# Rebalancing the residual products between the vector and Pool engines, double-buffering the x split, moving its stores to the scalar queue, and reordering the per-pair refills

A Trainium2 kernel in raw Bass, reviewed for correctness before it was run.

## The reference

~~~python
import numpy as np
import jax
import jax.numpy as jnp
def _softmax(x, axis=-1):
    return jax.nn.softmax(x, axis=axis)
def _gelu(x):
    return jax.nn.gelu(x, approximate=True)
def _silu(x):
    return jax.nn.silu(x)
def _sigmoid(x):
    return jax.nn.sigmoid(x)
def _layernorm(x, axis=-1, eps=1e-05):
    m = jnp.mean(x, axis=axis, keepdims=True)
    v = jnp.var(x, axis=axis, keepdims=True)
    return (x - m) / jnp.sqrt(v + eps)
def _scatter_add(tgt, idx, src, axis=0):
    return tgt.at[idx].add(src)
def _segment_sum(src, seg, n):
    return jax.ops.segment_sum(src, seg, n)
kernel_name = 'mk_rec_standalone_d1_rec_r8_f6c60e'
def setup_inputs(seed: int=0):
    np.random.seed(seed)
    _w = jnp.asarray
    def _rec_inputs():
        import jax
        import jax.numpy as jnp
        _rk = jax.random.key(seed)
        r_x = -0.000520686 + 1.00062 * jax.random.normal(jax.random.fold_in(_rk, 1), (512, 32, 32), jnp.float32)
        return r_x
    r_x = _rec_inputs()
    def _L0_rec_setup():
        import jax, jax.numpy as jnp
        import numpy as np
        def _cin(x, Ws, bs):
            B, F, D = x.shape
            h = x
            directs = []
            n_layers = len(Ws)
            for i, (W, b) in enumerate(zip(Ws, bs)):
                O = W.shape[0]
                H = h.shape[1]
                z = jnp.einsum('bhd,bmd,ohm->bod', h, x, W.reshape(O, H, F))
                z = jax.nn.relu(z + b[None, :, None])
                if i < n_layers - 1:
                    half = O // 2
                    h, direct = (z[:, :half, :], z[:, half:, :])
                else:
                    direct = z
                directs.append(direct)
            out = jnp.concatenate(directs, axis=1)
            return jnp.sum(out, axis=-1)
        key = jax.random.key(seed)
        ks = jax.random.split(key, 4)
        B, F, D = (256, 32, 32)
        x = jax.random.normal(ks[0], (B, F, D), dtype=jnp.float32)
        W0 = jax.random.normal(ks[1], (128, 32 * F), dtype=jnp.float32) * 0.05
        W1 = jax.random.normal(ks[2], (128, 64 * F), dtype=jnp.float32) * 0.05
        W2 = jax.random.normal(ks[3], (1, 64 * F), dtype=jnp.float32) * 0.05
        return {'x': x, 'W0': W0, 'b0': jnp.zeros((128,), jnp.float32), 'W1': W1, 'b1': jnp.zeros((128,), jnp.float32), 'W2': W2, 'b2': jnp.zeros((1,), jnp.float32)}
    _L0_rec_all = _L0_rec_setup()
    _L0_rec_in = {k: v for k, v in _L0_rec_all.items() if k in ('W0', 'b0', 'W1', 'b1', 'W2', 'b2')}
    del _L0_rec_all
    return {'r_x': r_x, 'L0_rec_W0': _L0_rec_in['W0'], 'L0_rec_b0': _L0_rec_in['b0'], 'L0_rec_W1': _L0_rec_in['W1'], 'L0_rec_b1': _L0_rec_in['b1'], 'L0_rec_W2': _L0_rec_in['W2'], 'L0_rec_b2': _L0_rec_in['b2']}
def reference(r_x, L0_rec_W0, L0_rec_b0, L0_rec_W1, L0_rec_b1, L0_rec_W2, L0_rec_b2):
    import jax
    import jax.numpy as jnp
    def _L0_rec_ref(x, W0, b0, W1, b1, W2, b2):
        import jax, jax.numpy as jnp
        import numpy as np
        def _cin(x, Ws, bs):
            B, F, D = x.shape
            h = x
            directs = []
            n_layers = len(Ws)
            for i, (W, b) in enumerate(zip(Ws, bs)):
                O = W.shape[0]
                H = h.shape[1]
                z = jnp.einsum('bhd,bmd,ohm->bod', h, x, W.reshape(O, H, F))
                z = jax.nn.relu(z + b[None, :, None])
                if i < n_layers - 1:
                    half = O // 2
                    h, direct = (z[:, :half, :], z[:, half:, :])
                else:
                    direct = z
                directs.append(direct)
            out = jnp.concatenate(directs, axis=1)
            return jnp.sum(out, axis=-1)
        return _cin(x, (W0, W1, W2), (b0, b1, b2))
    y = _L0_rec_ref(r_x, L0_rec_W0, L0_rec_b0, L0_rec_W1, L0_rec_b1, L0_rec_W2, L0_rec_b2)
    return y
_drawn_inputs = setup_inputs
def setup_inputs(seed=0):
    import zlib
    import numpy as np
    out = dict(_drawn_inputs(seed))
    spreads = {'L0_rec_b0': (0.0, 0.1), 'L0_rec_b1': (0.0, 0.1)}
    factors = {}
    for name, (base, spread) in spreads.items():
        noise = np.random.default_rng([zlib.crc32(name.encode()), seed]).standard_normal(out[name].shape)
        drawn = base * np.exp(spread * noise) if base else spread * noise
        out[name] = jnp.asarray(drawn.astype(out[name].dtype))
    for name, factor in factors.items():
        out[name] = (out[name] * factor).astype(out[name].dtype)
    return out
~~~

## The kernel before

This version passed the check below.

~~~python
from contextlib import ExitStack
import concourse.bass as bass
from concourse import mybir
F32 = mybir.dt.float32
F32R = mybir.dt.float32r
BF16 = mybir.dt.bfloat16
ALU = mybir.AluOpType
ACT = mybir.ActivationFunctionType
AX_X = mybir.AxisListType.X
P = 128
FIELDS = 32
D = 32
CHUNK = 512
PAIR = 2 * CHUNK
HALF = 64
T0 = 5
T1 = 16
SLOTS = T0 + T1
SYM_ROWS = 16 * FIELDS + FIELDS // 2
PARTS = 3
RING = 7
AHEAD = 4
GROUP = 4
LO_ON_VECTOR = (4, 6, 8, 10, 12, 14, 16, 18)
LO_LAG = 2
B_PAIR = PAIR // D
LAYER2_TILE = 3
BLOCKS = PAIR // P
Q = PAIR // 4
STACKED = T0 - 1
PARTS_AT = {T0 + 5 * g + 2 * step: (step, g + 1) for g in range(3) for step in range(PARTS)}
CUTS = {T0 + 5 * g + 2 * step + 1: (step, g + 1) for g in range(3) for step in range(PARTS - 1)}
def count_lo(k, on_vector, first=0):
    return sum((s in LO_ON_VECTOR) == on_vector for s in range(first, k + 1))
class Slot:
    def __init__(self, i, k, last=False):
        first = T0 if last else 0
        self.k, self.i = k, i
        self.layer1 = k >= T0
        self.pair = i if self.layer1 else i + 1
        self.tile = k - T0 if self.layer1 else k
        self.before = T0 + SLOTS * i + (k - first)
        self.done = self.before + 1
        self.ring = (T0 + (SLOTS * i if last else 0) + k - first) % RING
        if self.layer1 and self.tile < 2:
            self.spread_free = None if isinstance(i, int) and i == 0 else self.before - 1 - (T0 - first)
        else:
            self.spread_free = self.before - 1
        self.on_vector = k in LO_ON_VECTOR
        self.stacked = k == STACKED
        self.lo = (count_lo(T0 - 1, self.on_vector) + count_lo(SLOTS - 1, self.on_vector) * i
                   + count_lo(k, self.on_vector, first))
class FirstSlot(Slot):
    def __init__(self, k):
        self.k, self.layer1, self.pair, self.tile = k, False, 0, k
        self.before, self.done = k, k + 1
        self.ring = k % RING
        self.on_vector = k in LO_ON_VECTOR
        self.stacked = k == STACKED
        self.lo = count_lo(k, self.on_vector)
def cin_kernel(nc, x, x_wrapped, x_cols, w0_straight, w0_mirrored, b0, w1, b1, w2, b2, sel, ident, pick_b, out):
    n_cols = x.shape[1]
    pairs = n_cols // PAIR
    last = pairs - 1
    q_cols = n_cols // 4
    group_cols = GROUP * Q
    samples = n_cols // D
    with ExitStack() as ctx:
        def sb(name, shape, dt=F32):
            return ctx.enter_context(nc.sbuf_tensor(name, shape, dt))
        def psum(name, shape):
            return ctx.enter_context(nc.psum_tensor(name, shape, F32))
        def sem(name):
            return ctx.enter_context(nc.semaphore(name))
        w0a = sb("w0a", [P, T0, P])
        w0b = sb("w0b", [P, T0, P])
        w1s = sb("w1s", [P, T1, P])
        w0_hi = sb("w0_hi", [P, T0, P], F32R)
        w0_lo = sb("w0_lo", [P, STACKED, P], F32R)
        w1_hi = sb("w1_hi", [P, T1, P], F32R)
        w1_lo = sb("w1_lo", [P, T1, P], F32R)
        w2s = sb("w2s", [HALF, FIELDS])
        b0s = sb("b0s", [P, 1])
        b1s = sb("b1s", [P, 1])
        b2s = sb("b2s", [P, 1])
        sels = sb("sels", [PARTS * FIELDS, T1, P], BF16)
        idents = sb("idents", [P, P])
        pick_bs = sb("pick_bs", [P, 4])
        xq = sb("xq", [P, group_cols])
        xq_parts = sb("xq_parts", [P, PARTS, group_cols], BF16)
        xp = sb("xp", [PARTS * FIELDS, PAIR], BF16)
        x4 = sb("x4", [P, PAIR])
        x_shifted = sb("x_shifted", [P, T0, PAIR])
        xt = sb("xt", [P, n_cols // P * FIELDS])
        prod = sb("prod", [P, RING, PAIR])
        hi = sb("hi", [P, RING, PAIR], F32R)
        lo = sb("lo", [P, RING, PAIR], F32R)
        h1 = sb("h1", [P, PAIR])
        h2 = sb("h2", [HALF, PAIR])
        direct = sb("direct", [P, PAIR])
        sums = sb("sums", [P, samples + B_PAIR])
        v = sb("v", [P, BLOCKS * FIELDS])
        z2_in = sb("z2_in", [P, BLOCKS * pairs])
        z2 = sb("z2", [P, BLOCKS * pairs])
        res = sb("res", [P, 4, P + 1])
        xe = psum("xe", [P, 2, 2, CHUNK])
        acc0 = psum("acc0", [P, 2, CHUNK])
        acc1 = psum("acc1", [P, 2, CHUNK])
        parts_dram = nc.dram_tensor("parts_scratch", (P, PARTS, q_cols), BF16, kind="Internal").ap()
        x_shifted_zeroed = sem("x_shifted_zeroed")
        w0_loaded = sem("w0_loaded")
        w1_loaded = sem("w1_loaded")
        small_loaded = sem("small_loaded")
        final_loaded = sem("final_loaded")
        w0_summed = sem("w0_summed")
        w_hi_ready = sem("w_hi_ready")
        w_lo_ready = sem("w_lo_ready")
        xq_loaded = sem("xq_loaded")
        part_ready = sem("part_ready")
        rest_ready = sem("rest_ready")
        parts_stored = sem("parts_stored")
        xp_loaded = sem("xp_loaded")
        layer0_loaded = sem("layer0_loaded")
        xt_loaded = sem("xt_loaded")
        xe_ready = sem("xe_ready")
        prod_ready = sem("prod_ready")
        hi_ready = sem("hi_ready")
        lo_vector_ready = sem("lo_vector_ready")
        lo_pool_ready = sem("lo_pool_ready")
        slot_done = sem("slot_done")
        h1_ready = sem("h1_ready")
        direct0_ready = sem("direct0_ready")
        direct1_ready = sem("direct1_ready")
        h2_ready = sem("h2_ready")
        direct_summed = sem("direct_summed")
        u_ready = sem("u_ready")
        v_ready = sem("v_ready")
        z2_summed = sem("z2_summed")
        z2_ready = sem("z2_ready")
        turned = sem("turned")
        z2_final = sem("z2_final")
        res_ready = sem("res_ready")
        stored = sem("stored")
        block = ctx.enter_context(nc.Block())
        x_q = x.rearrange("m (q j i) -> j m q i", j=4, i=Q)
        parts_q = parts_dram.rearrange("(j m) r n -> r m j n", j=4)
        n_groups = pairs // GROUP
        layer0_dmas = 4 + 4 + 3
        @block.sync
        def _(sp):
            def load_xq(g):
                if g:
                    sp.wait_ge(part_ready, PARTS * g)
                for j in range(4):
                    sp.dma_start(xq[j * FIELDS:(j + 1) * FIELDS, :].rearrange("p (q i) -> p q i", i=Q),
                                 x_q[j][:, g * GROUP:(g + 1) * GROUP, :]).then_inc(xq_loaded, 16)
            def store_parts(g):
                sp.wait_ge(part_ready, PARTS * (g + 1))
                sp.dma_start(parts_dram[:, :, g * group_cols:(g + 1) * group_cols], xq_parts[:, :, :]).then_inc(parts_stored, 16)
            def load_parts(q):
                for r in range(PARTS):
                    sp.dma_start(xp[r * FIELDS:(r + 1) * FIELDS, :].rearrange("p (j i) -> p j i", i=Q),
                                 parts_q[r][:, :, bass.ds(q * Q, Q)]).then_inc(xp_loaded, 16)
            def load_layer0(q):
                cols = bass.ds(q * PAIR, PAIR)
                for j in range(4):
                    rows = slice(j * FIELDS, (j + 1) * FIELDS)
                    sp.dma_start(x4[rows, :], x[:, cols]).then_inc(layer0_loaded, 16)
                    for_tiles = bass.AP(x_wrapped.tensor, j * n_cols, [[n_cols, FIELDS], [4 * n_cols, STACKED], [1, n_cols]])
                    sp.dma_start(x_shifted[rows, 0:STACKED, :], for_tiles[:, :, cols]).then_inc(layer0_loaded, 16)
                    if j < 3:
                        rest = slice(j * FIELDS, j * FIELDS + FIELDS // 2)
                        sp.dma_start(x_shifted[rest, STACKED, :], x[FIELDS // 2:, cols]).then_inc(layer0_loaded, 16)
            sp.wait_ge(x_shifted_zeroed, 1)
            load_layer0(0)
            sp.dma_start(w0a[:, :, :], w0_straight).then_inc(w0_loaded, 16)
            sp.dma_start(w0b[:, :, :], w0_mirrored).then_inc(w0_loaded, 16)
            load_xq(0)
            sp.dma_start(w1s[:, :, :], w1).then_inc(w1_loaded, 16)
            sp.dma_start(b0s[:, :], b0).then_inc(small_loaded, 16)
            sp.dma_start(b1s[:, :], b1).then_inc(small_loaded, 16)
            sp.dma_start(w2s[:, :], w2.rearrange("a (h m) -> (a h) m", m=FIELDS)).then_inc(small_loaded, 16)
            sp.dma_start(b2s[:, :], b2).then_inc(small_loaded, 16)
            sp.dma_start(sels[:, :, :], sel).then_inc(small_loaded, 16)
            store_parts(0)
            sp.wait_ge(parts_stored, 16)
            load_parts(0)
            sp.wait_ge(prod_ready, T0)
            load_layer0(1)
            for g in range(1, n_groups):
                load_xq(g)
                if g == 1:
                    sp.dma_start(xt[:, :], x_cols).then_inc(xt_loaded, 16)
                    sp.dma_start(idents[:, :], ident).then_inc(final_loaded, 16)
                    sp.dma_start(pick_bs[:, :], pick_b).then_inc(final_loaded, 16)
                store_parts(g)
            sp.wait_ge(parts_stored, 16 * n_groups)
            with sp.Fori(2, pairs) as q:
                sp.wait_ge(xe_ready, T1 * (q - 1))
                load_parts(q - 1)
                sp.wait_ge(prod_ready, T0 + SLOTS * (q - 2) + T0)
                load_layer0(q)
            sp.wait_ge(xe_ready, T1 * last)
            load_parts(last)
            sp.wait_ge(res_ready, 9)
            sp.dma_start(out.rearrange("(q r) c -> q r c", r=4), res[:, :, :]).then_inc(stored, 16)
            sp.wait_ge(stored, 16)
        @block.tensor
        def _(pe):
            def spread(slot):
                if slot.tile == 0:
                    pe.wait_ge(xp_loaded, 16 * PARTS * (slot.pair + 1))
                if slot.spread_free is not None:
                    pe.wait_ge(prod_ready, slot.spread_free)
                for c in range(2):
                    mm = pe.matmul(xe[:, slot.tile % 2, c, :], sels[:, slot.tile, :], xp[:, c * CHUNK:(c + 1) * CHUNK],
                                   start=True, stop=True)
                mm.then_inc(xe_ready, 1)
            def contract(slot, c):
                acc = acc1 if slot.layer1 else acc0
                w_hi, w_lo, tiles = (w1_hi, w1_lo, T1) if slot.layer1 else (w0_hi, w0_lo, T0)
                cols = slice(c * CHUNK, (c + 1) * CHUNK)
                if c == 0:
                    pe.wait_ge(hi_ready, slot.done)
                    if slot.stacked:
                        pe.wait_ge(lo_vector_ready if slot.on_vector else lo_pool_ready, slot.lo)
                first, final = slot.tile == 0, slot.tile == tiles - 1
                if slot.stacked:
                    mm = pe.matmul(acc[:, c, :], w_hi[:, slot.tile, :], hi[:, slot.ring, cols], start=False, stop=True)
                    if c == 1:
                        mm.then_inc(slot_done, 1)
                    return
                pe.matmul(acc[:, c, :], w_hi[:, slot.tile, :], hi[:, slot.ring, cols], start=first, stop=False)
                pe.matmul(acc[:, c, :], w_lo[:, slot.tile, :], hi[:, slot.ring, cols], start=False, stop=False)
                if c == 0:
                    pe.wait_ge(lo_vector_ready if slot.on_vector else lo_pool_ready, slot.lo)
                mm = pe.matmul(acc[:, c, :], w_hi[:, slot.tile, :], lo[:, slot.ring, cols], start=False, stop=final)
                if c == 1:
                    mm.then_inc(slot_done, 1)
            def layer2(i, place, free):
                pe.wait_ge(prod_ready, free)
                pe.wait_ge(h2_ready, i + 1)
                for a in range(BLOCKS):
                    mm = pe.matmul(xe[:, place, 0, a * FIELDS:(a + 1) * FIELDS], h2[:, a * P:(a + 1) * P], w2s[:, :],
                                   start=True, stop=True)
                mm.then_inc(u_ready, 1)
            def body(i, is_first=False, is_last=False, before_last=False):
                first_k = T0 if is_last else 0
                slots = [Slot(i, k, is_last) for k in range(first_k, SLOTS)]
                after = [] if is_last else [Slot(i + 1, k, before_last) for k in range(T0 if before_last else 0, SLOTS)]
                ahead = slots[AHEAD:] + after[:AHEAD]
                for n, slot in enumerate(slots):
                    if slot.k == 0:
                        pe.wait_ge(h1_ready, 2 * (i + 1))
                        pe.wait_ge(direct0_ready, i + 1)
                    if slot.k == T0 and not is_first:
                        pe.wait_ge(direct1_ready, i)
                        pe.wait_ge(h2_ready, i)
                    if n < len(ahead) and ahead[n].layer1:
                        if slot.layer1 and slot.tile == LAYER2_TILE + 1 and not is_first:
                            pe.wait_ge(v_ready, i)
                        spread(ahead[n])
                    for c in range(2):
                        contract(slot, c)
                    if slot.layer1 and slot.tile == LAYER2_TILE and not is_first:
                        layer2(i - 1, (slot.tile + 1 + AHEAD) % 2, slot.done + AHEAD - 1)
            pe.wait_ge(w_hi_ready, 1)
            pe.wait_ge(w_lo_ready, 2)
            opening = [FirstSlot(k) for k in range(T0)]
            for slot in opening:
                for c in range(2):
                    contract(slot, c)
            pe.wait_ge(w_hi_ready, 2)
            pe.wait_ge(w_lo_ready, 3)
            pe.wait_ge(small_loaded, 16 * 5)
            body(0, is_first=True)
            with pe.Fori(1, last - 1) as i:
                body(i)
            body(last - 1, before_last=True)
            body(last, is_last=True)
            layer2(last, 0, T0 + SLOTS * last + T1)
            pe.wait_ge(final_loaded, 32)
            pe.wait_ge(direct_summed, pairs + 1)
            for r in range(4):
                if r >= 2:
                    pe.wait_ge(res_ready, 2 * (r - 1))
                for half in range(2):
                    rows = slice(half * HALF, (half + 1) * HALF)
                    start = half * B_PAIR + r
                    mm = pe.transpose((acc0, acc1)[half][:, r % 2, 0:HALF],
                                      sums[rows, start:start + samples - 3:4], idents[rows, rows])
                mm.then_inc(turned, 1)
            pe.wait_ge(z2_ready, 1)
            pe.matmul(xe[:, 1, 0, 0:4], z2[:, :], pick_bs[:, :], start=True, stop=True).then_inc(z2_final, 1)
        @block.vector
        def _(dve):
            dve.memset(x_shifted[:, STACKED, :], 0.0).then_inc(x_shifted_zeroed, 1)
            def cut(step, g):
                dve.wait_ge(part_ready, PARTS * g + step + 1)
                dve.tensor_tensor(xq[:, :], xq[:, :], xq_parts[:, step, :], ALU.subtract).then_inc(rest_ready, 1)
            dve.wait_ge(w0_loaded, 32)
            dve.tensor_tensor(w0a[:, :, :], w0a[:, :, :], w0b[:, :, :], ALU.add).then_inc(w0_summed, 1)
            dve.wait_ge(w_hi_ready, 1)
            dve.tensor_tensor(w0_lo[:, :, :], w0a[:, 0:STACKED, :], w0_hi[:, 0:STACKED, :].bitcast(F32), ALU.subtract).then_inc(w_lo_ready, 1)
            mid = slice(FIELDS, 2 * FIELDS)
            dve.tensor_tensor(w0_hi[mid, STACKED, :], w0a[mid, STACKED, :], w0_hi[mid, STACKED, :].bitcast(F32),
                              ALU.subtract).then_inc(w_lo_ready, 1)
            def multiply(slot):
                if not isinstance(slot.done, int) or slot.done > RING:
                    dve.wait_ge(slot_done, slot.done - RING)
                if slot.layer1:
                    dve.wait_ge(xe_ready, T1 * slot.pair + slot.tile + 1)
                    spread = xe[:, slot.tile % 2, :, :].rearrange("p c n -> p (c n)")
                    dve.tensor_tensor(prod[:, slot.ring, :], spread, h1[:, :], ALU.mult).then_inc(prod_ready, 1)
                else:
                    dve.tensor_tensor(prod[:, slot.ring, :], x_shifted[:, slot.tile, :], x4[:, :],
                                      ALU.mult).then_inc(prod_ready, 1)
            def make_lo(slot):
                dve.wait_ge(hi_ready, slot.done)
                rows = slice(2 * FIELDS, 3 * FIELDS) if slot.stacked else slice(0, P)
                to = hi if slot.stacked else lo
                dve.tensor_tensor(to[rows, slot.ring, :], prod[rows, slot.ring, :], hi[rows, slot.ring, :].bitcast(F32),
                                  ALU.subtract).then_inc(lo_vector_ready, 1)
            def slots_of(slots, after):
                for n, slot in enumerate(slots):
                    multiply(slot)
                    if n >= LO_LAG and slots[n - LO_LAG].on_vector:
                        make_lo(slots[n - LO_LAG])
                    after(slot)
                for slot in slots[-LO_LAG:]:
                    if slot.on_vector:
                        make_lo(slot)
            def sum_direct(i, rows):
                dve.tensor_reduce(sums[rows, bass.ds(i * B_PAIR, B_PAIR)],
                                  direct[rows, :].rearrange("p (b d) -> p b d", d=D), AX_X, ALU.add).then_inc(direct_summed, 1)
            def layer2(i, place):
                dve.wait_ge(u_ready, i + 1)
                dve.tensor_tensor(v[:, :], xe[:, place, 0, 0:BLOCKS * FIELDS],
                                  xt[:, bass.ds(i * (BLOCKS * FIELDS), BLOCKS * FIELDS)], ALU.mult).then_inc(v_ready, 1)
                dve.wait_ge(v_ready, i + 1)
                dve.tensor_reduce(z2_in[:, bass.ds(i * BLOCKS, BLOCKS)], v[:, :].rearrange("p (a m) -> p a m", m=FIELDS),
                                  AX_X, ALU.add).then_inc(z2_summed, 1)
            def body(i, is_first=False, is_last=False):
                def after(slot):
                    if slot.k == T0 - 1:
                        dve.wait_ge(h1_ready, 2 * (i + 1))
                    if is_first and slot.k in CUTS:
                        cut(*CUTS[slot.k])
                    if slot.layer1 and slot.tile == LAYER2_TILE + AHEAD:
                        dve.wait_ge(direct0_ready, i + 1)
                        if not is_first:
                            dve.wait_ge(direct1_ready, i)
                        sum_direct(i, slice(0, HALF) if is_first else slice(0, P))
                        if not is_first:
                            layer2(i - 1, (slot.tile + 1) % 2)
                if is_last:
                    dve.wait_ge(h1_ready, 2 * (i + 1))
                else:
                    dve.wait_ge(layer0_loaded, 16 * layer0_dmas * (i + 2))
                slots_of([Slot(i, k, is_last) for k in range(T0 if is_last else 0, SLOTS)], after)
            dve.wait_ge(layer0_loaded, 16 * layer0_dmas)
            slots_of([FirstSlot(k) for k in range(T0)], lambda slot: None)
            cut(0, 0)
            dve.wait_ge(w_hi_ready, 2)
            dve.tensor_tensor(w1_lo[:, :, :], w1s[:, :, :], w1_hi[:, :, :].bitcast(F32), ALU.subtract).then_inc(w_lo_ready, 1)
            cut(1, 0)
            body(0, is_first=True)
            dve.wait_ge(xt_loaded, 16)
            with dve.Fori(1, last) as i:
                body(i)
            body(last, is_last=True)
            dve.wait_ge(direct1_ready, pairs)
            sum_direct(pairs, slice(HALF, P))
            layer2(last, 0)
            for r in range(4):
                dve.wait_ge(turned, r + 1)
                for half, acc in enumerate((acc0, acc1)):
                    dve.tensor_copy(res[:, r, half * HALF:(half + 1) * HALF], acc[:, r % 2, 0:HALF]).then_inc(res_ready, 1)
            dve.wait_ge(z2_final, 1)
            dve.tensor_copy(res[:, :, P:P + 1], xe[:, 1, 0, 0:4].rearrange("p (r a) -> p r a", a=1)).then_inc(res_ready, 1)
        @block.gpsimd
        def _(pool):
            def slots_of(slots):
                for slot in slots:
                    if not slot.on_vector:
                        pool.wait_ge(hi_ready, slot.done)
                        pool.tensor_tensor(lo[:, slot.ring, :], prod[:, slot.ring, :], hi[:, slot.ring, :].bitcast(F32),
                                           ALU.subtract).then_inc(lo_pool_ready, 1)
            slots_of([FirstSlot(k) for k in range(T0)])
            with pool.Fori(0, last) as i:
                slots_of([Slot(i, k) for k in range(SLOTS)])
            slots_of([Slot(last, k, True) for k in range(T0, SLOTS)])
        @block.scalar
        def _(act):
            def part(step, g):
                if step:
                    act.wait_ge(rest_ready, step + 2 * g)
                else:
                    act.wait_ge(xq_loaded, 64 * (g + 1))
                    if g:
                        act.wait_ge(parts_stored, 16 * g)
                act.activation(xq_parts[:, step, :], xq[:, :], ACT.Copy).then_inc(part_ready, 1)
            act.wait_ge(w0_summed, 1)
            act.activation(w0_hi[:, :, :], w0a[:, :, :], ACT.Copy).then_inc(w_hi_ready, 1)
            def make_hi(slot):
                act.wait_ge(prod_ready, slot.done)
                act.activation(hi[:, slot.ring, :], prod[:, slot.ring, :], ACT.Copy).then_inc(hi_ready, 1)
            def leave_layer0(i, done, is_first=False):
                act.wait_ge(slot_done, done)
                if not is_first:
                    act.wait_ge(prod_ready, T0 + SLOTS * i)
                for half in range(2):
                    act.activation(h1[half * HALF:(half + 1) * HALF, :],
                                   acc0[0:HALF, :, :].rearrange("p c n -> p (c n)"), ACT.Relu,
                                   bias=b0s[0:HALF, :]).then_inc(h1_ready, 1)
                if not is_first:
                    act.wait_ge(direct_summed, i)
                act.activation(direct[0:HALF, :], acc0[HALF:P, :, :].rearrange("p c n -> p (c n)"), ACT.Relu,
                               bias=b0s[HALF:P, :]).then_inc(direct0_ready, 1)
            def leave_layer1(i, done):
                act.wait_ge(slot_done, done)
                act.wait_ge(direct_summed, i + 1)
                act.activation(h2[:, :], acc1[0:HALF, :, :].rearrange("p c n -> p (c n)"), ACT.Relu,
                               bias=b1s[0:HALF, :]).then_inc(h2_ready, 1)
                act.activation(direct[HALF:P, :], acc1[HALF:P, :, :].rearrange("p c n -> p (c n)"), ACT.Relu,
                               bias=b1s[HALF:P, :]).then_inc(direct1_ready, 1)
            def body(i, is_first=False, is_last=False):
                leave_layer0(i, T0 if is_first else T0 + SLOTS * (i - 1) + T0, is_first)
                for slot in [Slot(i, k, is_last) for k in range(T0 if is_last else 0, SLOTS)]:
                    make_hi(slot)
                    if not is_first and slot.k == (T0 if is_last else T0 - 2):
                        leave_layer1(i - 1, T0 + SLOTS * i)
                    if is_first and slot.k in PARTS_AT:
                        part(*PARTS_AT[slot.k])
            for k in range(T0):
                make_hi(FirstSlot(k))
                if k == 1:
                    part(0, 0)
            act.wait_ge(w1_loaded, 16)
            act.activation(w1_hi[:, :, :], w1s[:, :, :], ACT.Copy).then_inc(w_hi_ready, 1)
            part(1, 0)
            part(2, 0)
            act.wait_ge(small_loaded, 16 * 5)
            body(0, is_first=True)
            with act.Fori(1, last) as i:
                body(i)
            body(last, is_last=True)
            leave_layer1(last, T0 + SLOTS * last + T1)
            act.wait_ge(z2_summed, pairs)
            act.activation(z2[:, :], z2_in[:, :], ACT.Relu, bias=b2s[:, :]).then_inc(z2_ready, 1)
def kernel(r_x, L0_rec_W0, L0_rec_b0, L0_rec_W1, L0_rec_b1, L0_rec_W2, L0_rec_b2):
    import numpy as np
    import ml_dtypes
    import concourse.bacc as bacc
    from concourse.bass_utils import run_bass_kernel_spmd
    samples, fields, d = r_x.shape
    x = np.ascontiguousarray(np.asarray(r_x).transpose(1, 0, 2)).reshape(fields, samples * d)
    x_cols = np.ascontiguousarray(x.reshape(fields, -1, P).transpose(2, 1, 0)).reshape(P, -1)
    w0 = np.asarray(L0_rec_W0).reshape(P, fields, fields)
    straight = np.zeros((P, T0, P), w0.dtype)
    mirrored = np.zeros((P, T0, P), w0.dtype)
    for s in range(17):
        m = np.arange(fields if s < 16 else fields // 2)
        for copy in range(3 if s == 16 else 1):
            rows = (s % 4 + copy) * fields + m
            straight[rows, s // 4] = w0[:, m, (m + s) % fields].T
            if s:
                mirrored[rows, s // 4] = w0[:, (m + s) % fields, m].T
    w1 = np.asarray(L0_rec_W1).reshape(P, HALF, T1, 2).transpose(3, 1, 2, 0)
    w1 = np.ascontiguousarray(w1).reshape(P, T1, P)
    sel = np.zeros((PARTS, fields, T1, P), np.float32)
    for t in range(T1):
        for half in range(2):
            sel[:, 2 * t + half, t, half * HALF:(half + 1) * HALF] = 1
    sel = sel.reshape(PARTS * fields, T1, P).astype(ml_dtypes.bfloat16)
    ident = np.eye(P, dtype=np.float32)
    pick_b = np.repeat(np.eye(4, dtype=np.float32), d, axis=0)
    arrays = {
        "x": x, "x_wrapped": np.concatenate([x, x[:fields // 2]]), "x_cols": x_cols, "w0_straight": straight, "w0_mirrored": mirrored,
        "b0": np.asarray(L0_rec_b0).reshape(P, 1), "w1": w1, "b1": np.asarray(L0_rec_b1).reshape(P, 1),
        "w2": np.asarray(L0_rec_W2), "b2": np.ascontiguousarray(np.broadcast_to(np.asarray(L0_rec_b2).reshape(1, 1), (P, 1))),
        "sel": sel, "ident": ident, "pick_b": pick_b,
    }
    nc = bacc.Bacc("TRN2", target_bir_lowering=False, num_devices=1)
    ins = {n: nc.dram_tensor(f"in_{n}", v.shape, mybir.dt.from_np(v.dtype), kind="ExternalInput").ap()
           for n, v in arrays.items()}
    out = nc.dram_tensor("out_0", (samples, P + 1), F32, kind="ExternalOutput").ap()
    cin_kernel(nc, *ins.values(), out)
    r = run_bass_kernel_spmd(nc, [{f"in_{n}": v for n, v in arrays.items()}], core_ids=[0])
    return r.results[0]["out_0"]
~~~

## The change

The change aims to shorten stalls in a three-layer CIN kernel. It spreads the residual (`lo`) subtractions differently between VectorE and GpSimd and runs the small layer-2 matmuls two tiles later. It gives `xq` two places so that the next column group loads while the current one is being split, and it issues the scratch stores from the scalar engine that produces the parts. The sync engine then refills layer-0 operands as soon as their products exist, and no longer waits for the end of the pair.

~~~diff
--- before.py
+++ after.py
@@ -20,12 +20,12 @@
 PARTS = 3
 RING = 7
 AHEAD = 4
 GROUP = 4
-LO_ON_VECTOR = (4, 6, 8, 10, 12, 14, 16, 18)
+LO_ON_VECTOR = (1, 4, 7, 9, 14, 16, 19)
 LO_LAG = 2
 B_PAIR = PAIR // D
-LAYER2_TILE = 3
+LAYER2_TILE = 5
 BLOCKS = PAIR // P
 Q = PAIR // 4
 STACKED = T0 - 1
 PARTS_AT = {T0 + 5 * g + 2 * step: (step, g + 1) for g in range(3) for step in range(PARTS)}
@@ -85,9 +85,9 @@
         b2s = sb("b2s", [P, 1])
         sels = sb("sels", [PARTS * FIELDS, T1, P], BF16)
         idents = sb("idents", [P, P])
         pick_bs = sb("pick_bs", [P, 4])
-        xq = sb("xq", [P, group_cols])
+        xq = sb("xq", [P, 2, group_cols])
         xq_parts = sb("xq_parts", [P, PARTS, group_cols], BF16)
         xp = sb("xp", [PARTS * FIELDS, PAIR], BF16)
         x4 = sb("x4", [P, PAIR])
         x_shifted = sb("x_shifted", [P, T0, PAIR])
@@ -114,9 +114,9 @@
         final_loaded = sem("final_loaded")
         w0_summed = sem("w0_summed")
         w_hi_ready = sem("w_hi_ready")
         w_lo_ready = sem("w_lo_ready")
-        xq_loaded = sem("xq_loaded")
+        xq_loaded = [sem(f"xq_loaded{place}") for place in range(2)]
         part_ready = sem("part_ready")
         rest_ready = sem("rest_ready")
         parts_stored = sem("parts_stored")
         xp_loaded = sem("xp_loaded")
@@ -148,16 +148,13 @@
         layer0_dmas = 4 + 4 + 3
         @block.sync
         def _(sp):
             def load_xq(g):
-                if g:
-                    sp.wait_ge(part_ready, PARTS * g)
+                if g >= 2:
+                    sp.wait_ge(part_ready, PARTS * (g - 1))
                 for j in range(4):
-                    sp.dma_start(xq[j * FIELDS:(j + 1) * FIELDS, :].rearrange("p (q i) -> p q i", i=Q),
-                                 x_q[j][:, g * GROUP:(g + 1) * GROUP, :]).then_inc(xq_loaded, 16)
-            def store_parts(g):
-                sp.wait_ge(part_ready, PARTS * (g + 1))
-                sp.dma_start(parts_dram[:, :, g * group_cols:(g + 1) * group_cols], xq_parts[:, :, :]).then_inc(parts_stored, 16)
+                    sp.dma_start(xq[j * FIELDS:(j + 1) * FIELDS, g % 2, :].rearrange("p (q i) -> p q i", i=Q),
+                                 x_q[j][:, g * GROUP:(g + 1) * GROUP, :]).then_inc(xq_loaded[g % 2], 16)
             def load_parts(q):
                 for r in range(PARTS):
                     sp.dma_start(xp[r * FIELDS:(r + 1) * FIELDS, :].rearrange("p (j i) -> p j i", i=Q),
                                  parts_q[r][:, :, bass.ds(q * Q, Q)]).then_inc(xp_loaded, 16)
@@ -181,26 +178,27 @@
             sp.dma_start(b1s[:, :], b1).then_inc(small_loaded, 16)
             sp.dma_start(w2s[:, :], w2.rearrange("a (h m) -> (a h) m", m=FIELDS)).then_inc(small_loaded, 16)
             sp.dma_start(b2s[:, :], b2).then_inc(small_loaded, 16)
             sp.dma_start(sels[:, :, :], sel).then_inc(small_loaded, 16)
-            store_parts(0)
             sp.wait_ge(parts_stored, 16)
             load_parts(0)
             sp.wait_ge(prod_ready, T0)
             load_layer0(1)
-            for g in range(1, n_groups):
-                load_xq(g)
-                if g == 1:
-                    sp.dma_start(xt[:, :], x_cols).then_inc(xt_loaded, 16)
-                    sp.dma_start(idents[:, :], ident).then_inc(final_loaded, 16)
-                    sp.dma_start(pick_bs[:, :], pick_b).then_inc(final_loaded, 16)
-                store_parts(g)
-            sp.wait_ge(parts_stored, 16 * n_groups)
-            with sp.Fori(2, pairs) as q:
+            load_xq(1)
+            load_xq(2)
+            sp.dma_start(xt[:, :], x_cols).then_inc(xt_loaded, 16)
+            sp.dma_start(idents[:, :], ident).then_inc(final_loaded, 16)
+            sp.dma_start(pick_bs[:, :], pick_b).then_inc(final_loaded, 16)
+            load_xq(3)
+            def refill(q):
+                sp.wait_ge(prod_ready, T0 + SLOTS * (q - 2) + T0)
+                load_layer0(q)
                 sp.wait_ge(xe_ready, T1 * (q - 1))
                 load_parts(q - 1)
-                sp.wait_ge(prod_ready, T0 + SLOTS * (q - 2) + T0)
-                load_layer0(q)
+            refill(2)
+            sp.wait_ge(parts_stored, 16 * n_groups)
+            with sp.Fori(3, pairs) as q:
+                refill(q)
             sp.wait_ge(xe_ready, T1 * last)
             load_parts(last)
             sp.wait_ge(res_ready, 9)
             sp.dma_start(out.rearrange("(q r) c -> q r c", r=4), res[:, :, :]).then_inc(stored, 16)
@@ -296,9 +294,9 @@
         def _(dve):
             dve.memset(x_shifted[:, STACKED, :], 0.0).then_inc(x_shifted_zeroed, 1)
             def cut(step, g):
                 dve.wait_ge(part_ready, PARTS * g + step + 1)
-                dve.tensor_tensor(xq[:, :], xq[:, :], xq_parts[:, step, :], ALU.subtract).then_inc(rest_ready, 1)
+                dve.tensor_tensor(xq[:, g % 2, :], xq[:, g % 2, :], xq_parts[:, step, :], ALU.subtract).then_inc(rest_ready, 1)
             dve.wait_ge(w0_loaded, 32)
             dve.tensor_tensor(w0a[:, :, :], w0a[:, :, :], w0b[:, :, :], ALU.add).then_inc(w0_summed, 1)
             dve.wait_ge(w_hi_ready, 1)
             dve.tensor_tensor(w0_lo[:, :, :], w0a[:, 0:STACKED, :], w0_hi[:, 0:STACKED, :].bitcast(F32), ALU.subtract).then_inc(w_lo_ready, 1)
@@ -395,12 +393,15 @@
             def part(step, g):
                 if step:
                     act.wait_ge(rest_ready, step + 2 * g)
                 else:
-                    act.wait_ge(xq_loaded, 64 * (g + 1))
+                    act.wait_ge(xq_loaded[g % 2], 64 * (g // 2 + 1))
                     if g:
                         act.wait_ge(parts_stored, 16 * g)
-                act.activation(xq_parts[:, step, :], xq[:, :], ACT.Copy).then_inc(part_ready, 1)
+                act.activation(xq_parts[:, step, :], xq[:, g % 2, :], ACT.Copy).then_inc(part_ready, 1)
+            def store_parts(g):
+                act.wait_ge(part_ready, PARTS * (g + 1))
+                act.dma_start(parts_dram[:, :, g * group_cols:(g + 1) * group_cols], xq_parts[:, :, :]).then_inc(parts_stored, 16)
             act.wait_ge(w0_summed, 1)
             act.activation(w0_hi[:, :, :], w0a[:, :, :], ACT.Copy).then_inc(w_hi_ready, 1)
             def make_hi(slot):
                 act.wait_ge(prod_ready, slot.done)
@@ -429,8 +430,10 @@
                 for slot in [Slot(i, k, is_last) for k in range(T0 if is_last else 0, SLOTS)]:
                     make_hi(slot)
                     if not is_first and slot.k == (T0 if is_last else T0 - 2):
                         leave_layer1(i - 1, T0 + SLOTS * i)
+                    if is_first and slot.k - 1 in PARTS_AT and PARTS_AT[slot.k - 1][0] == PARTS - 1:
+                        store_parts(PARTS_AT[slot.k - 1][1])
                     if is_first and slot.k in PARTS_AT:
                         part(*PARTS_AT[slot.k])
             for k in range(T0):
                 make_hi(FirstSlot(k))
@@ -439,8 +442,9 @@
             act.wait_ge(w1_loaded, 16)
             act.activation(w1_hi[:, :, :], w1s[:, :, :], ACT.Copy).then_inc(w_hi_ready, 1)
             part(1, 0)
             part(2, 0)
+            store_parts(0)
             act.wait_ge(small_loaded, 16 * 5)
             body(0, is_first=True)
             with act.Fori(1, last) as i:
                 body(i)
~~~

## The check

The check is the build for the chip, then a run in the instruction-level simulator with its race detector on. The run must end, and the outputs must be finite and agree with the reference within bounds. The ways it can end:

A. it passes
B. a data race: two accesses to the same memory (SBUF, PSUM or DRAM) that nothing orders, a PSUM bank conflict among them
C. a semaphore race: a wait that different increments can meet, or an increment or clear that is not ordered with a wait and can change what the wait sees
D. deadlock or hang: instructions wait on each other for ever, whether the build finds the cycle, the simulator stops, or the run times out
E. NaN or inf turns up in an output or on the way
F. wrong values: finite, but they differ from the reference by more than the check allows
G. a read of memory that was never written or still holds another tile's data, or an access out of bounds
H. the build refuses the kernel: no space, an operand or instruction that the hardware rules do not allow, or a check of the builder such as low-precision accumulation
I. the chip stops the program with an error

## The review, before the run

With n_cols = 16384 there are 16 pairs and 4 groups, and `group_cols` is 1024.

**`xq`, two places.** SP loads it, DVE cuts it and ACT reads it.
- `load_xq(2)` overwrites place 0 behind `part_ready >= 3`. That is met by `part(2,0)`, which itself waited `rest_ready >= 2`, the last cut of group 0.
- `load_xq(3)` waits `part_ready >= 6`, the same for group 1.
- Each `xq_loaded[place]` reaches 64, then 128. The second batch is issued only after the first wait has passed, so the counts cannot mix.
- `part(0,2)` and `part(0,3)` both wait for 128, as they should.

**`xq_parts` and `parts_stored`.** The store waits `part_ready >= 3(g+1)` on ACT. Stores 1, 2 and 3 fall at k = 10, 15 and 20 of body 0.
- `part(0,g)` waits `parts_stored >= 16*g` before overwriting, so one store is in flight at a time.
- At k = 10 and 15 ACT blocks on the DMA it has just issued. That costs time, but the DMA needs nothing further from ACT.

**Scratch in DRAM.** `refill(2)` now runs before `sp.wait_ge(parts_stored, 16 * n_groups)`, so `load_parts(1)` can precede the last store.
- It reads columns 256–511 of each quarter. Those belong to group 0, covered by the earlier `parts_stored >= 16`.
- Store 2 is finished by then. `xe_ready >= 16` needs the product of k = 18, which follows `cut(0,3)`. That cut follows `part(0,3)`, which waited for 48.
- Store 3 is unordered with this read, but it writes columns 3072–4095. The bytes are disjoint though interleaved by row. Only a detector that compares bounding ranges would object.
- `load_parts(2)` and later come after 64.

**Refill order.** `load_layer0(q)` still waits `prod_ready >= 10 + 21(q-2)`, when every reader of `x4` and `x_shifted` is done. `load_parts(q-1)` still waits `xe_ready >= 16(q-1)`.
- Body q-2 needs only what `refill(q-1)` loaded, so the swap closes no cycle.
- The static `refill(2)` plus `Fori(3, pairs)` cover layer-0 loads 2 to 15. The total is 16 × 176, matching DVE's largest wait at i = 14.
- SP's wait for part 6 before `refill(2)` depends only on body 0, whose operands were issued earlier.

**`LO_ON_VECTOR`.** Slot 4 stays in the set, as the stacked in-place residual requires.
- The opening has two vector slots (1 and 4) and three Pool slots. A full body has 7 and 14. The `count_lo` formula gives these numbers, and both engines emit in slot order.
- Slot 19 is produced by the `slots[-LO_LAG:]` tail. PE needs it at k = 19, where the slots ahead are layer 0 and no spread waits. In body last-1 the slots ahead are layer-1 spreads of the last pair: `xp` is reloaded by SP, and the products needed precede `make_lo(19)` or come later from a DVE that waits on nothing from contract 19.
- `make_lo(1)` waits on ACT's second `hi` of the body, which depends on earlier slots only.
- Ring reuse is still guarded by `slot_done >= done - RING`.

**`LAYER2_TILE` 5.** Both sides compute place 10 % 2 = 0.
- PE waits `slot.done + AHEAD - 1`, the product of tile 8, the last user of place 0. Tile 9 is already in place 1.
- DVE reads after multiplying tile 9. The spread of tile 10 waits `v_ready >= i`.
- DVE's wait on `u_ready` needs contracts up to k = 10. Their vector residuals (1, 4, 7 and 9 in a full body) are emitted by k = 11, before the wait at k = 14.
- `h2` is not rewritten until `slot_done` covers the whole body.

**Space and rules.** SBUF grows by 4 KiB to about 201,000 bytes per partition. The Trainium skill's SBUF page gives about 208 KiB usable, which is 212,992. There is one more semaphore. The ACT-issued DMA copies bf16 to bf16, and the DMA page counts ACT as a hardware descriptor queue.

**Numerics.** The same subtractions are done on different engines. No operand, layout or dtype changes.

**Least trusted place:** `load_parts(1)` beside store 3 in the scratch tensor. By bytes they do not meet.

Chances: A 87, B 5, C 2, D 3, E 0.5, F 1, G 0.5, H 1, I 0.
Forecast: A

## The result

The version passed the check.

## An earlier try

An earlier version of this change failed with a semaphore race:

~~~text
SemaphoreRace: Activation (I-1763) waits for semaphore $108 xq_loaded >= 128, which can be met by SP (I-92) (incremented it to 80), SP (I-93) (incremented it to 96), SP (I-94) (incremented it to 112), SP (I-95) (incremented it to 128) and also by SP (I-97) (incremented it to 144), SP (I-98) (incremented it to 160), SP (I-99) (incremented it to 176), SP (I-100) (incremented it to 192): on hardware the wait may pass after either.
~~~

From that version to this one:

~~~diff
--- before.py
+++ after.py
@@ -21,10 +21,10 @@
 RING = 7
 AHEAD = 4
 GROUP = 4
-LO_ON_VECTOR = (4, 6, 8, 10, 12, 14, 16, 18)
+LO_ON_VECTOR = (1, 4, 7, 9, 14, 16, 19)
 LO_LAG = 2
 B_PAIR = PAIR // D
-LAYER2_TILE = 3
+LAYER2_TILE = 5
 BLOCKS = PAIR // P
 Q = PAIR // 4
 STACKED = T0 - 1
@@ -115,7 +115,7 @@
         w0_summed = sem("w0_summed")
         w_hi_ready = sem("w_hi_ready")
         w_lo_ready = sem("w_lo_ready")
-        xq_loaded = sem("xq_loaded")
+        xq_loaded = [sem(f"xq_loaded{place}") for place in range(2)]
         part_ready = sem("part_ready")
         rest_ready = sem("rest_ready")
         parts_stored = sem("parts_stored")
@@ -153,7 +153,7 @@
                     sp.wait_ge(part_ready, PARTS * (g - 1))
                 for j in range(4):
                     sp.dma_start(xq[j * FIELDS:(j + 1) * FIELDS, g % 2, :].rearrange("p (q i) -> p q i", i=Q),
-                                 x_q[j][:, g * GROUP:(g + 1) * GROUP, :]).then_inc(xq_loaded, 16)
+                                 x_q[j][:, g * GROUP:(g + 1) * GROUP, :]).then_inc(xq_loaded[g % 2], 16)
             def load_parts(q):
                 for r in range(PARTS):
                     sp.dma_start(xp[r * FIELDS:(r + 1) * FIELDS, :].rearrange("p (j i) -> p j i", i=Q),
@@ -394,7 +394,7 @@
                 if step:
                     act.wait_ge(rest_ready, step + 2 * g)
                 else:
-                    act.wait_ge(xq_loaded, 64 * (g + 1))
+                    act.wait_ge(xq_loaded[g % 2], 64 * (g // 2 + 1))
                     if g:
                         act.wait_ge(parts_stored, 16 * g)
                 act.activation(xq_parts[:, step, :], xq[:, g % 2, :], ACT.Copy).then_inc(part_ready, 1)
~~~

## Which parts matter

Each of these was run through the same check:

- the change without its part at lines 152 to 185 (from `if g:`) of the kernel before: was refused by the build ("ValueError: Input dims and shape must have the same length. input_dims = [["p"], ["q", "i"]], input_shape = [32, 2, 1024] /   line 496, in kernel: cin_kernel(nc, *ins.values(), out) /   line 149, in cin_kernel: @block.sync")

## Why

**Counting the loads of `xq`.** This is the one place where a run shows the danger. The earlier try already had two places for `xq`, but one semaphore for both. The detector reported that the wait `xq_loaded >= 128` "can be met by" I-92 to I-95 and "also by" I-97 to I-100.

With two places, `load_xq(2)` needs only `part_ready >= 3`, so it is issued while `load_xq(1)` may still be in flight. Nothing holds it until ACT has passed its wait for group 1, so pieces of the later load can fill the count. The Trainium skill's DMA page gives the same rule: a semaphore shared by two transfers in flight does not say which has landed, so each slot needs its own.

The passing version has one semaphore per place and waits `64 * (g // 2 + 1)`. Place 0 takes groups 0 and 2. `load_xq(2)` follows `part(2, 0)`, and ACT took the wait for 64 before that. Place 1 takes groups 1 and 3, and `load_xq(3)` waits `part_ready >= 6` in the same way. Each wait therefore has one possible set of increments.

**Reuse of `xq`.** The guard `sp.wait_ge(part_ready, PARTS * (g - 1))` covers ACT's last read. It covers the vector cuts too, because `part(2, g - 2)` waited on `rest_ready`. One group less, `PARTS * (g - 2)`, would let `load_xq(3)` overwrite group 1 before it has been split; `load_xq(2)` would still be held by SP's earlier wait `parts_stored >= 16` (not run).

**Stores on the scalar queue.** `act.wait_ge(part_ready, PARTS * (g + 1))` makes the DMA wait for the activations that fill `xq_parts`, although one engine issues both. `act.wait_ge(parts_stored, 16 * g)` holds the next overwrite. It also keeps one store in flight, so SP's wait for 16 can only mean store 0. Dropping either wait would leave accesses unordered (not run).

**Scratch reads before the last store.** `refill(2)` comes before `sp.wait_ge(parts_stored, 16 * n_groups)`. Its `load_parts(1)` reads columns 256 to 511, written by store 0. Store 3, the only one that may still be running, writes columns 3072 to 4095. The check accepted this. Reading a later pair there, from a group not yet stored, would have raced (not run).

**Refill order.** `load_layer0(q)` and `load_parts(q - 1)` changed places, but each keeps its own wait. `refill(2)` and `Fori(3, pairs)` together cover layer-0 loads 2 to 15.

**The residual split.** PE's counts, the vector stream and the Pool stream all derive from `LO_ON_VECTOR`. Slot 4 had to stay in the set: the Pool stream writes all rows into `lo`, while the stacked tile needs its rows 64 to 95 in `hi`.

**Layer 2, two tiles later.** PE computes `(slot.tile + 1 + AHEAD) % 2` at tile 5 and DVE `(slot.tile + 1) % 2` at tile 9. Both give place 0. PE waits for the product of tile 8, and the spread of tile 10 waits on `v_ready`.

**What the runs do not settle.** The step from the earlier try also changed `LO_ON_VECTOR` and `LAYER2_TILE`. No run isolates the semaphore change; the message, which names `xq_loaded`, and the code tie the failure to it. The run without the part at lines 152 to 185 was refused because the old two-dimensional slice met a three-dimensional `xq`. It shows that those lines belong together with the new shape, and says nothing about ordering. No timing is shown.

## On a chip

The pass leaves open whether the chip rounds the float32r copies as the simulator does, and whether the new balance is faster; nothing shown bears on either. The ordering rests on semaphore waits and program order visible in the code, and `load_parts(1)` may run beside store 3 on disjoint scratch bytes; no run above was on a chip.

## The review in hindsight

The forecast was right. The deciding step was the count per place: "The second batch is issued only after the first wait has passed, so the counts cannot mix." That is the property the earlier try lacked, and the review derived it from the waits on `part_ready` and `rest_ready`.

The place it trusted least, `load_parts(1)` beside store 3, was worked out in columns and held. The chain from `xe_ready >= 16` through the product of k = 18 and `cut(0,3)` to `parts_stored >= 48` also checks out by count: 24 products are five from the opening and 19 from body 0.

The review stated that the counts cannot mix but did not say how close the alternative was. With a single semaphore `load_xq(2)` could be in flight before ACT has passed its wait for group 1. That is a gap in explanation, not an error.

## What to carry to other kernels

When a buffer gains a second place, check whether two of its loads can now be in flight together. If they can, give each place its own DMA semaphore, and check that the next load into a place is issued only after every consumer has passed its wait for the previous one and finished with its bytes. When a buffer's shape changes, check every access to it: here the old load lines alone were enough for the build to refuse the kernel.
